# Token-shift gated scan branch and four rounds of top-two expert mixing

A Trainium2 kernel in Tile, and a series of changes to it. Each change is traced through the code, then its result is given.

The kernel normalises 4096 tokens in four units of T = 1024 columns, then runs four rounds in which `route` picks the top two of four experts and `w1_chunk` and `w2_chunk` apply them to `cur`. Weights are scaled by S = 1024, and weights and activations are split into fp16 high and low parts for the PE; ScalarE applies GELU and tanh, VectorE forms residuals and weighted sums, and the weights reach all partitions through a DRAM tile `row`. `w2_chunk` trails `w1_chunk` by LAG = 3 chunks, and from round 1 on the generator `filler` interleaves the scan branch, whose result `sT` is used by `finish`. Tile derives all semaphores from the tile accesses, and `issue_after` edges add a preferred order on single queues. PSUM is filled by two `ph` tiles of two banks each, two `py` banks and two `pm` banks.

## The inputs

The reference program's inputs, by name, type and shape:

~~~text
L0_attn_x: float32 [16, 256, 128]
L0_attn_x_r: float32 [1, 1, 128]
L0_attn_x_w: float32 [1, 1, 128]
L0_attn_x_k: float32 [1, 1, 128]
L0_attn_x_v: float32 [1, 1, 128]
L0_attn_x_a: float32 [1, 1, 128]
L0_attn_x_g: float32 [1, 1, 128]
L0_attn_W_r: float32 [128, 128]
L0_attn_W_w: float32 [128, 128]
L0_attn_W_k: float32 [128, 128]
L0_attn_W_v: float32 [128, 128]
L0_attn_W_a: float32 [128, 128]
L0_attn_W_g: float32 [128, 128]
L0_attn_W_out: float32 [128, 128]
L0_attn_b_out: float32 [128]
L0_attn_gn_w: float32 [128]
L0_attn_gn_b: float32 [128]
L0_ffn_Wg: float32 [4, 128, 4]
L0_ffn_bg: float32 [4, 4]
L0_ffn_W1: float32 [4, 128, 512]
L0_ffn_b1: float32 [4, 512]
L0_ffn_W2: float32 [4, 512, 128]
L0_ffn_b2: float32 [4, 128]
~~~

## The kernel

This version passes the check below.

~~~python
from contextlib import ExitStack, contextmanager
import concourse.bass as bass
import concourse.tile as tile
from concourse import mybir
from concourse.masks import make_identity
from concourse._compat import with_exitstack
F32 = mybir.dt.float32
F16 = mybir.dt.float16
I32 = mybir.dt.int32
AF = mybir.ActivationFunctionType
ALU = mybir.AluOpType
AX = mybir.AxisListType
PSUM = bass.MemoryType.PSUM
DRAM = bass.MemoryType.DRAM
P = 128
NTOK = 4096
SEQ = 256
D = 128
E = 4
FF = 512
NF = FF // P
R = 4
G = 16
H = 512
T = 2 * H
NU = NTOK // T
NB = T // SEQ
LEAD = 4
S = 1024.0
LN_EPS = 1e-5
GN_EPS = 0.00064
LAG = 3
BEHIND = 3
AHEAD = 4
WARM = 12
@with_exitstack
def mixer_moe(ctx: ExitStack, tc, x, xT, wmixT, mix, woutT, vec, wg, bg, w1, b1, w2, b2, outT):
    nc = tc.nc
    def pool(name, bufs, **kw):
        return ctx.enter_context(tc.tile_pool(name=name, bufs=bufs, **kw))
    const = pool("const", 1)
    dram = pool("dram", 2, space=DRAM)
    big = pool("big", 1)
    xs = pool("xs", 5)
    hid = pool("hid", LAG + 1)
    gel = pool("gel", 2)
    cwp = pool("cwp", 6)
    tmp = pool("tmp", 2)
    sm = pool("sm", 2)
    at = pool("at", 1)
    ps_h = pool("ps_h", 2, space=PSUM)
    ps_y = pool("ps_y", 2, space=PSUM)
    ps_m = pool("ps_m", 2, space=PSUM)
    nc.scalar.preload_act_table(AF.Gelu_apprx_tanh)
    idle = const.tile([P, H], F16, name="idle")
    nc.vector.memset(idle, 0.0)
    warm = ps_h.tile([P, T], F32, tag="ph", name="warm")
    for _ in range(WARM):
        nc.tensor.matmul(warm[:, :H], lhsT=idle[:, :P], rhs=idle, start=True, stop=True)
    xtok = x.rearrange("(u j p) d -> u p j d", p=P, j=4)
    xt = {}
    def load_x(i):
        xt[i] = tmp.tile([P, 4, D], F32, tag="xt", name=f"xt{i}", bufs=4)
        for k in ((0, 2), (2, 4)) if i == 0 else ((0, 4),):
            eng = nc.scalar if k == (2, 4) else nc.sync
            eng.dma_start(out=xt[i][:, slice(*k)], in_=xtok[i][:, slice(*k)])
    w1f, w2f = {}, {}
    def load_expert(e, eng):
        w1f[e] = tmp.tile([P, FF], F32, tag="w1f", name=f"w1f{e}")
        w2f[e] = tmp.tile([P, NF, D], F32, tag="w2f", name=f"w2f{e}")
        eng.dma_start(out=w1f[e], in_=w1[e])
        eng.dma_start(out=w2f[e], in_=w2[e].rearrange("(c p) h -> p c h", p=P))
    def loaded(name, src, eng, shape=None):
        t = const.tile(shape or list(src.shape), F32, name=name)
        eng.dma_start(out=t, in_=src)
        return t
    load_x(0)
    load_x(1)
    load_expert(0, nc.scalar)
    b1s = loaded("b1s", b1, nc.scalar)
    wgf = loaded("wgf", wg, nc.sync)
    bgb = loaded("bgb", bg.rearrange("r e -> (r e)").partition_broadcast(P), nc.sync, [P, R * E])
    bgb = bgb.rearrange("p (r e) -> p r e", e=E)
    b2f = loaded("b2f", b2, nc.sync)
    load_expert(1, nc.sync)
    load_x(2)
    load_x(3)
    wmf = loaded("wmf", wmixT, nc.sync)
    mixs = loaded("mixs", mix, nc.sync)
    wof = loaded("wof", woutT, nc.sync)
    vecs = loaded("vecs", vec, nc.sync)
    gn_w, gn_b = vecs[:, 1:2], vecs[:, 2:3]
    power = const.tile([P, 4], F32, name="power")
    nc.gpsimd.memset(power, -0.5)
    ident = const.tile([P, P], F32, name="ident")
    make_identity(nc, ident)
    above = const.tile([P, T // P, E, E], F32, name="above")
    nc.gpsimd.memset(above, 0.0)
    def split_w(hi, lo, src):
        nc.scalar.activation(hi, src, AF.Copy, scale=S)
        nc.vector.scalar_tensor_tensor(lo, src, S, hi, ALU.mult, ALU.subtract)
    w1h = const.tile([P, E, FF], F16, name="w1h")
    w1l = const.tile([P, E, FF], F16, name="w1l")
    w2h = const.tile([P, E, NF, D], F16, name="w2h")
    w2l = const.tile([P, E, NF, D], F16, name="w2l")
    wgs = const.tile([P, R, 2, E], F16, name="wgs")
    b2s = const.tile([P, E], F32, name="b2s")
    def prep_w1(e, part=slice(0, FF)):
        split_w(w1h[:, e, part], w1l[:, e, part], w1f[e][:, part])
    def prep_w2(e):
        split_w(w2h[:, e], w2l[:, e], w2f[e])
    def prep_gate():
        split_w(wgs[:, :, 0, :], wgs[:, :, 1, :], wgf)
    wmh = const.tile([P, 6, D], F16, name="wmh")
    wml = const.tile([P, 6, D], F16, name="wml")
    woh = const.tile([P, D], F16, name="woh")
    wol = const.tile([P, D], F16, name="wol")
    bo2 = const.tile([P, 1], F32, name="bo2")
    cmat = const.tile([P, P], F16, name="cmat")
    bq = const.tile([P, NB, P], F32, name="bq")
    upper = const.tile([P, 1], F32, name="upper")
    back = const.tile([P, NB, P], F16, name="back")
    def keep(t, pattern, base, sign):
        nc.gpsimd.affine_select(t, t, pattern=pattern, base=base, channel_multiplier=sign,
                                compare_op=ALU.is_ge, fill=0.0)
    def band(t, width):
        v = t.rearrange("p (g w) -> p g w", w=width)
        n = v.shape[1]
        nc.gpsimd.memset(t, 1.0)
        keep(v, [[-8, n], [0, width]], 0, 1)
        keep(v, [[8, n], [0, width]], 7, -1)
    def prep_branch():
        split_w(wmh, wml, wmf)
        split_w(woh, wol, wof)
        nc.vector.tensor_scalar(bo2, vecs[:, 0:1], 0.5, None, ALU.mult)
        blk = tmp.tile([P, P], F32, tag="w1f", name="blk")
        band(blk, 8)
        nc.vector.scalar_tensor_tensor(blk, blk, -1.0 / 8, ident, ALU.mult, ALU.add)
        nc.vector.tensor_scalar(cmat, blk, 0.5, None, ALU.mult)
        grp = tmp.tile([P, G], F32, tag="w2f", name="grp")
        band(grp, 1)
        nc.gpsimd.memset(bq, 0.0)
        for q in range(NB):
            for k in (32 * q, 32 * q + G):
                nc.vector.tensor_scalar(bq[:, q, k:k + G], grp, 1.0 / 8, None, ALU.mult)
        up = tmp.tile([P, NB], F32, tag="xt", name="up", bufs=4)
        nc.gpsimd.memset(up, -1.0)
        keep(up, [[-32, NB]], -G, 1)
        keep(up, [[32, NB]], 2 * G - 1, -1)
        nc.vector.tensor_reduce(upper, up, AX.X, ALU.add)
        nc.gpsimd.memset(back, 0.0)
        for q in range(NB):
            v = back[:, q].rearrange("p (g w) -> p g w", w=8)
            for k in (32 * q, 32 * q + G):
                nc.gpsimd.affine_select(v, v, pattern=[[-1, G], [0, 8]], base=-k, channel_multiplier=1,
                                        compare_op=ALU.not_equal, fill=1.0 / 256)
    def rsqrt(dst, v, n, name):
        sh = sm.tile([P, n], I32, tag="rs_i", name=f"{name}_i", bufs=1)
        y = sm.tile([P, n], F32, tag="rs_y", name=f"{name}_y", bufs=1)
        a = sm.tile([P, n], F32, tag="rs_a", name=f"{name}_a", bufs=1)
        nc.vector.tensor_scalar(sh, v.bitcast(I32), 1, None, ALU.logical_shift_right)
        nc.vector.tensor_scalar(y.bitcast(I32), sh, -1.0, float(0x5F3759DF), ALU.mult, ALU.add)
        for it in range(3):
            nc.vector.tensor_tensor(a, y, y, ALU.mult)
            nc.vector.scalar_tensor_tensor(a, a, -0.5, v, ALU.mult, ALU.mult)
            nc.vector.scalar_tensor_tensor(dst if it == 2 else y, a, 1.5, y, ALU.add, ALU.mult)
    def by_seq(ap):
        return ap.rearrange("p (b t) -> p b t", t=SEQ)
    cur = [big.tile([P, T], F32, name=f"cur{u}") for u in range(NU)]
    xn, split, cws, sT = {}, {}, {}, {}
    def new_split(r, u):
        split[r, u] = (xs.tile([P, T], F16, tag="xh", name=f"xh{r}_{u}"),
                       xs.tile([P, T], F16, tag="xl", name=f"xl{r}_{u}"))
    def seqs(u, c, n, shift=0):
        return xn[u][:, c // SEQ:(c + n) // SEQ, LEAD - shift:LEAD - shift + SEQ]
    def layer_norm(u, h):
        t = xt[2 * u + h]
        nm = f"{u}{h}"
        st = sm.tile([P, 4, 6], F32, tag="ln_st", name=f"lnst{nm}")
        mv = sm.tile([P, 4, 2], F32, tag="ln_mv", name=f"lnmv{nm}")
        for j in range(4):
            nc.vector.bn_stats(st[:, j, :], t[:, j, :])
        for j in range(4):
            nc.vector.bn_aggr(mv[:, j, :], st[:, j, :])
        rs = sm.tile([P, 4], F32, tag="ln_rs", name=f"lnrs{nm}")
        mark = nc.vector.tensor_scalar(rs, mv[:, :, 1], LN_EPS, None, ALU.add)
        nc.gpsimd.tensor_tensor(rs, rs, power, ALU.pow)
        yield [mark]
        pt = ps_m.tile([P, H], F32, tag="pm", name=f"pln{nm}")
        for j in range(4):
            mark = nc.vector.tensor_scalar(t[:, j, :], t[:, j, :], mv[:, j, 0:1], rs[:, j:j + 1],
                                    ALU.subtract, ALU.mult)
            turned = nc.tensor.transpose(pt[:, j * P:(j + 1) * P], t[:, j, :], ident)
        if h == 0:
            xn[u] = big.tile([P, NB, LEAD + SEQ], F32, tag=f"xn{u}", name=f"xn{u}")
            nc.gpsimd.memset(xn[u][:, :, 0:LEAD], 0.0)
            new_split(0, u)
        yield [mark, turned]
        hi, lo = (s[:, h * H:(h + 1) * H] for s in split[0, u])
        yield [nc.scalar.copy(hi, pt), nc.vector.tensor_tensor(lo, pt, hi, ALU.subtract)]
        nc.vector.tensor_copy(seqs(u, h * H, H), by_seq(pt))
    def route(r, u, c, n):
        nm = f"{r}_{u}_{c}"
        nt = n // P
        hi, lo = split[r, u]
        pl = ps_m.tile([P, H], F32, tag="pm", name=f"pl{nm}")
        w = wgs[:, r].rearrange("p k e -> p (k e)")
        for j in range(nt):
            o = pl[:, 8 * j:8 * j + 8]
            tok = slice(c + j * P, c + (j + 1) * P)
            nc.tensor.matmul(o, lhsT=hi[:, tok], rhs=w, start=True, stop=False)
            nc.tensor.matmul(o, lhsT=lo[:, tok], rhs=w, start=False, stop=True)
        def small(name, shape=(E,)):
            return sm.tile([P, nt, *shape], F32, tag=f"{name}{nt}", name=f"{name}{nm}", bufs=1)
        lg = small("lg")
        nc.vector.tensor_reduce(lg, pl[:, :nt * 8].rearrange("p (t k e) -> p t e k", k=2, e=E), AX.X, ALU.add)
        nc.vector.scalar_tensor_tensor(lg, lg, 1.0 / S, bgb[:, None, r, :].to_broadcast([P, nt, E]),
                                       ALU.mult, ALU.add)
        gt = above[:, :nt]
        for e in range(E):
            if e > 0:
                nc.vector.tensor_tensor(gt[:, :, e, 0:e], lg[:, :, 0:e],
                                        lg[:, :, e:e + 1].to_broadcast([P, nt, e]), ALU.is_ge)
            if e < E - 1:
                nc.vector.tensor_tensor(gt[:, :, e, e + 1:], lg[:, :, e + 1:],
                                        lg[:, :, e:e + 1].to_broadcast([P, nt, E - 1 - e]), ALU.is_gt)
        rank, o1, o2, df, dl = (small(k) for k in ("rank", "o1", "o2", "df", "dl"))
        nc.vector.tensor_reduce(rank, gt, AX.X, ALU.add)
        nc.vector.tensor_scalar(o1, rank, 0.0, None, ALU.is_equal)
        nc.vector.tensor_scalar(o2, rank, 1.0, None, ALU.is_equal)
        nc.vector.tensor_tensor(df, o1, o2, ALU.subtract)
        nc.vector.tensor_tensor(dl, df, lg, ALU.mult)
        d, th = small("d", ()), small("th", ())
        nc.vector.tensor_reduce(d, dl, AX.X, ALU.add)
        nc.scalar.activation(th, d, AF.Tanh, scale=0.5)
        nc.vector.tensor_tensor(o1, o1, o2, ALU.add)
        nc.vector.tensor_tensor(df, df, th[:, :, None].to_broadcast([P, nt, E]), ALU.mult)
        nc.vector.tensor_tensor(o1, o1, df, ALU.add)
        cw = sm.tile([P, E, nt], F32, tag=f"cw{nt}", name=f"cw{nm}")
        nc.vector.tensor_scalar(cw.rearrange("p e t -> p t e"), o1, 0.5 / S, None, ALU.mult)
        yield
        pc = ps_m.tile([P, H], F32, tag="pm", name=f"pc{nm}")
        nc.tensor.transpose(pc[:E * nt, :P], cw.rearrange("p e t -> p (e t)"), ident)
        cs = sm.tile([E * nt, P], F32, tag="cs", name=f"cs{nm}")
        nc.scalar.copy(cs, pc[:E * nt, :P])
        row = dram.tile([E * nt, P], F32, tag="row", name=f"row{nm}")
        nc.sync.dma_start(out=row, in_=cs)
        for e in range(E):
            cwb = cwp.tile([P, T], F32, tag="cwb", name=f"cwb{nm}_{e}")
            nc.sync.dma_start(out=cwb[:, :n],
                              in_=row[e * nt:(e + 1) * nt].rearrange("a b -> (a b)").partition_broadcast(P))
            for k in range(0, n, H):
                cws[r, u, c + k, e] = (cwb, k)
    def branch(u):
        def wide(tag, name, dt=F32, n=T, **kw):
            return at.tile([P, n], dt, tag=tag, name=f"{name}{u}", **kw)
        halves = [slice(h * H, (h + 1) * H) for h in range(2)]
        here = seqs(u, 0, T)
        xx = wide("x", "xx")
        nc.vector.tensor_tensor(by_seq(xx), seqs(u, 0, T, 1), here, ALU.subtract)
        yield
        def mixed(m):
            xm = wide("m", f"xm{m}_")
            hi = wide("mh", f"xmh{m}_", F16, bufs=2)
            lo = wide("ml", f"xml{m}_", F16, bufs=2)
            nc.vector.scalar_tensor_tensor(by_seq(xm), by_seq(xx), mixs[:, m:m + 1], here, ALU.mult, ALU.add)
            nc.scalar.copy(hi, xm)
            nc.vector.tensor_tensor(lo, xm, hi, ALU.subtract)
            return hi, lo
        def project(wh, wl, hi, lo, name):
            for h, cols in enumerate(halves):
                pp = ps_m.tile([P, H], F32, tag="pm", name=f"p{name}{u}{h}")
                nc.tensor.matmul(pp, lhsT=wh, rhs=hi[:, cols], start=True, stop=False)
                nc.tensor.matmul(pp, lhsT=wh, rhs=lo[:, cols], start=False, stop=False)
                nc.tensor.matmul(pp, lhsT=wl, rhs=hi[:, cols], start=False, stop=True)
                yield cols, pp
        a, b, c, tg = wide("a", "a"), wide("b", "k"), wide("c", "st"), wide("g", "tg")
        for m, what in ((4, "a"), (2, "k"), (3, "v"), (1, "w"), (0, "r"), (5, "g")):
            hi, lo = mixed(m)
            yield
            for cols, pp in project(wmh[:, m], wml[:, m], hi, lo, what):
                yield
                if what == "a":
                    nc.scalar.activation(a[:, cols], pp, AF.Tanh, scale=0.5 / S)
                elif what == "k":
                    nc.scalar.activation(b[:, cols], pp, AF.Tanh, scale=1.0 / S)
                elif what == "v":
                    nc.vector.scalar_tensor_tensor(a[:, cols], pp, 0.5 / S, a[:, cols], ALU.mult, ALU.mult)
                elif what == "w":
                    nc.scalar.activation(b[:, cols], pp, AF.Tanh, scale=-0.5 / S)
                elif what == "r":
                    nc.scalar.activation(b[:, cols], pp, AF.Tanh, scale=0.5 / S)
                else:
                    nc.scalar.activation(tg[:, cols], pp, AF.Tanh, scale=0.5 / S)
                yield
            if what == "k":
                nc.vector.scalar_tensor_tensor(a, a, 1.0, b, ALU.add, ALU.mult)
            elif what == "w":
                nc.vector.tensor_scalar(b, b, 0.5, 0.5, ALU.mult, ALU.add)
                for q in range(NB):
                    sq = slice(q * SEQ, (q + 1) * SEQ)
                    nc.vector.tensor_tensor_scan(c[:, sq], b[:, sq], a[:, sq], 0.0, ALU.mult, ALU.add)
            elif what == "r":
                nc.vector.scalar_tensor_tensor(c, b, 1.0, c, ALU.add, ALU.mult)
            yield
        hi = wide("mh", "ch", F16, bufs=2)
        lo = wide("ml", "cl", F16, bufs=2)
        nc.scalar.copy(hi, c)
        nc.vector.tensor_tensor(lo, c, hi, ALU.subtract)
        yield
        ct, sq = wide("a", "ct"), wide("b", "sq")
        for h, cols in enumerate(halves):
            pc = ps_m.tile([P, H], F32, tag="pm", name=f"pct{u}{h}")
            nc.tensor.matmul(pc, lhsT=cmat, rhs=hi[:, cols], start=True, stop=False)
            nc.tensor.matmul(pc, lhsT=cmat, rhs=lo[:, cols], start=False, stop=True)
            yield
            nc.scalar.copy(ct[:, cols], pc)
            nc.scalar.activation(sq[:, cols], pc, AF.Square)
            yield
        pv = ps_m.tile([P, H], F32, tag="pm", name=f"pv{u}")
        for q in range(NB):
            nc.tensor.matmul(pv[:, :SEQ], lhsT=bq[:, q], rhs=sq[:, q * SEQ:(q + 1) * SEQ],
                             start=q == 0, stop=q == NB - 1)
        yield
        ve, rs = wide("ve", "ve", n=SEQ), wide("rs", "rs", n=SEQ)
        nc.vector.tensor_scalar(ve, pv[:, :SEQ], GN_EPS, 1.0 / 65536, ALU.add, ALU.mult)
        rsqrt(rs, ve, SEQ, f"gn{u}")
        yield
        rh, rr = wide("rh", "rh", F16, SEQ), wide("rr", "rr", F16, SEQ)
        nc.vector.tensor_copy(rh, rs)
        nc.vector.scalar_tensor_tensor(rr, rh, upper, rs, ALU.mult, ALU.add)
        yield
        for h, cols in enumerate(halves):
            pb = ps_m.tile([P, H], F32, tag="pm", name=f"pb{u}{h}")
            for q in range(2):
                o = pb[:, q * SEQ:(q + 1) * SEQ]
                nc.tensor.matmul(o, lhsT=back[:, 2 * h + q], rhs=rr, start=True, stop=True)
            yield
            nc.vector.tensor_tensor(ct[:, cols], ct[:, cols], pb, ALU.mult)
            yield
        nc.scalar.activation(sq, ct, AF.Identity, scale=gn_w, bias=gn_b)
        nc.vector.scalar_tensor_tensor(ct, tg, 1.0, sq, ALU.add, ALU.mult)
        yield
        hi = wide("mh", "oh", F16, bufs=2)
        lo = wide("ml", "ol", F16, bufs=2)
        nc.scalar.copy(hi, ct)
        nc.vector.tensor_tensor(lo, ct, hi, ALU.subtract)
        yield
        sT[u] = big.tile([P, T], F32, tag=f"xn{u}", name=f"sT{u}")
        for cols, po in project(woh, wol, hi, lo, "o"):
            yield
            nc.scalar.activation(sT[u][:, cols], po, AF.Identity, scale=0.25 / S, bias=bo2)
            yield
    xr = {}
    def load_residual(u):
        xr[u] = tmp.tile([P, T], F32, tag="xr", name=f"xr{u}", bufs=2)
        nc.sync.dma_start(out=xr[u], in_=xT[:, u * T:(u + 1) * T])
    def finish(u, c, n):
        cols = slice(c, c + n)
        t = tmp.tile([P, T], F32, tag="yt", name=f"ft{u}_{c}", bufs=3)
        m = tmp.tile([P, T], F32, tag="yt", name=f"fm{u}_{c}", bufs=3)
        o = xr[u][:, cols]
        nc.scalar.activation(t[:, :n], cur[u][:, cols], AF.Tanh, scale=0.5)
        nc.vector.tensor_tensor(m[:, :n], cur[u][:, cols], sT[u][:, cols], ALU.mult)
        nc.vector.scalar_tensor_tensor(m[:, :n], t[:, :n], 1.0, m[:, :n], ALU.add, ALU.mult)
        nc.vector.tensor_tensor(o, o, m[:, :n], ALU.add)
        nc.sync.dma_start(out=outT[:, u * T + c:u * T + c + n], in_=o)
    runs = []
    for r in range(R):
        for u in range(NU):
            ends = (r, u) == (R - 1, NU - 1)
            runs += [(r, u, 0, H), (r, u, H, H)] if ends else [(r, u, 0, T)]
    chunks = [(k, e, f) for k in range(len(runs)) for e in range(E) for f in range(NF)]
    hidden, acc, marks = {}, {}, {}
    def w1_chunk(i):
        k, e, f = chunks[i]
        r, u, c, n = runs[k]
        hi, lo = split[r, u]
        ph = ps_h.tile([P, T], F32, tag="ph", name=f"ph{i}")
        fs = slice(f * P, (f + 1) * P)
        for m, (w, part) in enumerate(((w1h, hi), (w1l, hi), (w1h, lo))):
            for o in range(0, n, H):
                mark = nc.tensor.matmul(ph[:, o:o + H], lhsT=w[:, e, fs], rhs=part[:, c + o:c + o + H],
                                        start=m == 0, stop=m == 2)
        g = gel.tile([P, T], F32, tag="g", name=f"g{i}")
        ghi = hid.tile([P, T], F16, tag="hi", name=f"hi{i}")
        glo = hid.tile([P, T], F16, tag="lo", name=f"lo{i}")
        b = b1s[:, e, f:f + 1]
        for o, p in ((0, H), (H, H)) if i == 0 else ((0, n),):
            nc.scalar.activation(ghi[:, o:o + p], ph[:, o:o + p], AF.Gelu_apprx_tanh, scale=1.0 / S, bias=b)
            nc.scalar.activation(g[:, o:o + p], ph[:, o:o + p], AF.Gelu_apprx_tanh, scale=1.0 / S, bias=b)
        marks[i] = [mark, nc.vector.tensor_tensor(glo[:, :n], g[:, :n], ghi[:, :n], ALU.subtract)]
        hidden[i] = (ghi, glo)
    def w2_chunk(i):
        k, e, f = chunks[i]
        r, u, c, n = runs[k]
        hi, lo = hidden.pop(i)
        if f == 0:
            for o in range(0, n, H):
                acc[o] = ps_y.tile([P, H], F32, tag="py", name=f"py{i}_{o}")
        for m, (w, part) in enumerate(((w2h, hi), (w2h, lo), (w2l, hi))):
            for o in range(0, n, H):
                nc.tensor.matmul(acc[o], lhsT=w[:, e, f], rhs=part[:, o:o + H],
                                 start=f == 0 and m == 0, stop=f == NF - 1 and m == 2)
        if f < NF - 1:
            return
        cols = slice(c, c + n)
        t = tmp.tile([P, T], F32, tag="yt", name=f"yt{i}", bufs=3)
        cwb, off = cws[r, u, c, e]
        for o in range(0, n, H):
            nc.vector.scalar_tensor_tensor(t[:, o:o + H], acc[o], b2s[:, e:e + 1], cwb[:, off + o:off + o + H],
                                           ALU.add, ALU.mult)
        if r == 0 and e == 0:
            nc.vector.tensor_tensor(by_seq(cur[u][:, cols]), seqs(u, c, n), by_seq(t[:, :n]), ALU.add)
        else:
            nc.vector.tensor_tensor(cur[u][:, cols], cur[u][:, cols], t[:, :n], ALU.add)
        if e < E - 1:
            return
        if r == R - 1:
            finish(u, c, n)
            return
        if c == 0:
            new_split(r + 1, u)
        nh, nl = (s[:, cols] for s in split[r + 1, u])
        nc.scalar.copy(nh, cur[u][:, cols])
        nc.vector.tensor_tensor(nl, cur[u][:, cols], nh, ALU.subtract)
    def branches():
        for u in range(NU):
            yield from branch(u)
    due = {}
    def at_chunk(r, u, c, e, f, *what):
        k = next(j for j, run in enumerate(runs) if run[:3] == (r, u, c))
        due.setdefault((k, e, f), []).extend(what)
    @contextmanager
    def after(instructions):
        with ExitStack() as stack:
            for one in instructions:
                stack.enter_context(tc.issue_after(one.ins))
            yield
    def behind(chunks_back, what, *args):
        def run(i):
            with after(marks[max(0, i - chunks_back)]):
                what(*args)
        return run
    def in_steps(steps, r, u, c, *places, begun=0):
        for k, (e, f) in enumerate(places, begun):
            at_chunk(r, u, c, e, f, behind(BEHIND, next, steps, None) if k else lambda i: next(steps))
    filler = iter(())
    def start_branches():
        nonlocal filler
        filler = branches()
    def b2_scaled():
        nc.vector.tensor_scalar(b2s, b2f, S, None, ALU.mult)
    at_chunk(0, 0, 0, 0, 2, lambda i: b2_scaled(), lambda i: load_expert(2, nc.sync))
    at_chunk(0, 0, 0, 1, 1, lambda i: load_expert(3, nc.sync))
    at_chunk(0, 0, 0, 0, 1, lambda i: prep_w2(0))
    for k, (e, f) in enumerate(((0, 2), (0, 3), (1, 1), (1, 2), (2, 1), (2, 2))):
        at_chunk(0, 0, 0, e, f, behind(1, (prep_w1, prep_w2)[k % 2], 1 + k // 2))
    for u in range(1, NU):
        for h in range(2):
            in_steps(layer_norm(u, h), 0, u - 1, 0, (1 + h, 1), (1 + h, 2), (1 + h, 2), (1 + h, 2))
    for i in range(4, 2 * NU):
        at_chunk(0, i // 2 - 1, 0, 0, 0, lambda i, j=i: load_x(j))
    for k in range(1, R * NU):
        places = ((2, 2), (2, 3)) if k < NU else ((1, 3), (2, 3))
        in_steps(route(*divmod(k, NU), 0, T), *divmod(k - 1, NU), 0, *places)
    at_chunk(0, 2, 0, 0, 0, lambda i: prep_branch())
    at_chunk(1, 0, 0, 0, 0, lambda i: start_branches())
    for u in range(NU):
        at_chunk(R - 1, u, 0, 2, 2, lambda i, u=u: load_residual(u))
    first = layer_norm(0, 0)
    placed = []
    second = layer_norm(0, 1)
    ready = next(first)
    with after(ready):
        ready = next(second)
    with after(ready):
        prep_w1(0, slice(0, P))
        prep_w1(0, slice(P, FF))
    for steps in (first, second) * 2:
        with after(ready):
            ready = next(steps)
        placed.append(ready)
    with after(ready):
        for steps in (first, second):
            next(steps, None)
        prep_gate()
    steps = route(0, 0, 0, T)
    with after(ready):
        next(steps)
    in_steps(steps, 0, 0, 0, (0, 2), begun=1)
    for i in range(len(chunks) + LAG):
        if i < len(chunks):
            with after(placed[1]):
                w1_chunk(i)
            with after(ready):
                for what in due.pop(chunks[i], ()):
                    what(i)
        if i >= LAG:
            w2_chunk(i - LAG)
        if i < len(chunks):
            for _ in range(2 - i % 2):
                behind(AHEAD, next, filler, None)(i)
    assert next(filler, "end") == "end" and not due
def kernel(**inputs):
    import numpy as np
    import concourse.bacc as bacc
    from concourse.bass_utils import run_bass_kernel_spmd as run
    a = {k.removeprefix("L0_"): np.asarray(v) for k, v in inputs.items()}
    x = a["attn_x"].reshape(NTOK, D)
    feeds = {
        "x": x,
        "xT": x.T,
        "wmixT": np.stack([a[f"attn_W_{c}"].T for c in "rwkvag"], axis=1),
        "mix": np.stack([a[f"attn_x_{c}"].reshape(D) for c in "rwkvag"], axis=1),
        "woutT": a["attn_W_out"].T,
        "vec": np.stack([a["attn_b_out"], a["attn_gn_w"], a["attn_gn_b"]], axis=1),
        "wg": a["ffn_Wg"].transpose(1, 0, 2),
        "bg": a["ffn_bg"],
        "w1": a["ffn_W1"],
        "b1": a["ffn_b1"].reshape(E, NF, P).transpose(2, 0, 1),
        "w2": a["ffn_W2"],
        "b2": a["ffn_b2"].T,
    }
    nc = bacc.Bacc("TRN2", target_bir_lowering=False, num_devices=1)
    arrays, args = {}, []
    for name, v in feeds.items():
        v = np.ascontiguousarray(v)
        arrays[f"in_{name}"] = v
        args.append(nc.dram_tensor(f"in_{name}", v.shape, mybir.dt.from_np(v.dtype), kind="ExternalInput").ap())
    args.append(nc.dram_tensor("out_T", (D, NTOK), F32, kind="ExternalOutput").ap())
    with tile.TileContext(nc) as tc:
        mixer_moe(tc, *args)
    r = run(nc, [arrays], core_ids=[0])
    got = r.results[0]["out_T"]
    return np.ascontiguousarray(got.T).reshape(a["attn_x"].shape)
~~~

## The check

Each version is built for the chip and then run in the instruction-level simulator with its race detector on. The run must end, and the outputs must be finite and agree with the reference within bounds. A version can fail by a data race (a PSUM bank conflict among them), a semaphore race, a deadlock, NaN or inf, wrong values, a read of memory that it has not written, or a refusal by the build. The simulator fills memory that was never written with NaN and refuses most reads of bytes that still belong to an earlier tile. Tile gives a tile its slot at its first write; tiles of one tag take their slots in the order in which the code first writes them, while other ready work may be reordered; a deadlock over slots is found when the kernel is built.

## Change 1, to the kernel above

~~~diff
--- before.py
+++ after.py
@@ -368,7 +368,7 @@
     runs = []
     for r in range(R):
         for u in range(NU):
-            ends = (r, u) == (R - 1, NU - 1)
+            ends = (r, u) in ((0, 0), (R - 1, NU - 1))
             runs += [(r, u, 0, H), (r, u, H, H)] if ends else [(r, u, 0, T)]
     chunks = [(k, e, f) for k in range(len(runs)) for e in range(E) for f in range(NF)]
     hidden, acc, marks = {}, {}, {}
~~~

The run of round 0, unit 0 is split into two runs of H columns each, as the last run already is. Two things are to be checked: whether every column of `ph` that the `i == 0` activations in `w1_chunk` read has been written by that chunk's matmuls, and whether the six `cwb` slots can serve `route` for the next unit while the second half-run reads its own.

`runs[0]` is now `(0, 0, 0, H)`, so chunk 0 has `n` = 512. Its matmuls run under `for o in range(0, n, H)`, which yields `o` = 0 alone, and they write `ph[:, 0:512]`. The activation loop `((0, H), (H, H)) if i == 0 else ((0, n),)` tests `i` and not `n`, so its second pass reads `ph[:, 512:1024]`. The only earlier tile of tag `ph` is `warm`, which wrote `warm[:, :H]`. The first activation of that second pass, into `ghi`, therefore reads PSUM that no line has written. On a chip the numbers would be harmless, since `glo` and `w2_chunk` use only the first 512 columns; the simulator's rule is what breaks.

`route(0, 0, 0, T)` holds four `cwb` slots, and unit 1's `route` at chunk 11 takes the other two. Its third tile waits for `w2_chunk(19)` to read expert 0's weights in the second half-run. Chunks 12 to 19 need nothing of unit 1's weights, so this place holds. The read of `ph` in chunk 0 ends the run.

Verdict: it reads memory that it has not written, or goes out of bounds.

Result: the version read memory that it had not written, or went out of bounds.

~~~text
RuntimeError: Attempt to read data for psum tensor ph0_275 (id: 5) accessed memory that's uninitialized
~~~

## Change 2, to the kernel above

~~~diff
--- before.py
+++ after.py
@@ -242,7 +242,7 @@
         pc = ps_m.tile([P, H], F32, tag="pm", name=f"pc{nm}")
         nc.tensor.transpose(pc[:E * nt, :P], cw.rearrange("p e t -> p (e t)"), ident)
         cs = sm.tile([E * nt, P], F32, tag="cs", name=f"cs{nm}")
-        nc.scalar.copy(cs, pc[:E * nt, :P])
+        nc.scalar.activation(cs, pc[:E * nt, :P], AF.Copy, scale=0.5 / S)
         row = dram.tile([E * nt, P], F32, tag="row", name=f"row{nm}")
         nc.sync.dma_start(out=row, in_=cs)
         for e in range(E):
~~~

The copy of `pc` into `cs` in `route` becomes an `AF.Copy` activation with `scale=0.5 / S`. Two things are to be checked: whether the factor `0.5 / S` enters the combine weights exactly once between `o1` and `cwb`, and whether the activation reads only the rows of `pc` that the transpose wrote and fills every row of `cs` that the DMA to `row` takes.

`cw` is already written by `nc.vector.tensor_scalar(cw.rearrange("p e t -> p t e"), o1, 0.5 / S, None, ALU.mult)`, where `o1` holds 1 + th for the first choice and 1 - th for the second. The transpose through `ident` keeps that value, and the new activation multiplies it by `0.5 / S` again on the way to `cs`. `row` and `cwb` then carry 1 + th and 1 - th times 1/2048 squared. In `w2_chunk`, `acc[o]` and `b2s` carry the factor S = 1024 once, and the tanh form needs one half, so a single 1/2048 is due. Every expert contribution added to `cur` is 2048 times too small, in all four rounds.

`route` is called with `n` = T, so `nt` = 8 and `E * nt` = 32. The transpose writes `pc[:32, :P]`, the activation reads exactly those rows, and `cs` has 32 rows, all filled before the DMA to `row`. This place holds.

`cur` stays close to the normalised input `xn`, all numbers remain finite, and `finish` multiplies its output from a `cur` that lacks the expert sums: the values are wrong.

Verdict: it gives wrong values.

Result: the version gave wrong values.

~~~text
output 0 (16, 256, 128): relative error 1.146e-01 (under 2e-2 is asked for); farthest at (1, 26, 9): 4.203904628753662 for 6.360311508178711
~~~

## Change 3, to the kernel above

~~~diff
--- before.py
+++ after.py
@@ -224,25 +224,22 @@
             if e < E - 1:
                 nc.vector.tensor_tensor(gt[:, :, e, e + 1:], lg[:, :, e + 1:],
                                         lg[:, :, e:e + 1].to_broadcast([P, nt, E - 1 - e]), ALU.is_gt)
-        rank, o1, o2, df, dl = (small(k) for k in ("rank", "o1", "o2", "df", "dl"))
+        rank, top, df, dl = (small(k) for k in ("rank", "top", "df", "dl"))
         nc.vector.tensor_reduce(rank, gt, AX.X, ALU.add)
-        nc.vector.tensor_scalar(o1, rank, 0.0, None, ALU.is_equal)
-        nc.vector.tensor_scalar(o2, rank, 1.0, None, ALU.is_equal)
-        nc.vector.tensor_tensor(df, o1, o2, ALU.subtract)
+        nc.vector.tensor_scalar(top, rank, 0.0, None, ALU.is_equal)
+        nc.vector.scalar_tensor_tensor(df, rank, 1.0, top, ALU.is_equal, ALU.subtract)
         nc.vector.tensor_tensor(dl, df, lg, ALU.mult)
         d, th = small("d", ()), small("th", ())
         nc.vector.tensor_reduce(d, dl, AX.X, ALU.add)
         nc.scalar.activation(th, d, AF.Tanh, scale=0.5)
-        nc.vector.tensor_tensor(o1, o1, o2, ALU.add)
         nc.vector.tensor_tensor(df, df, th[:, :, None].to_broadcast([P, nt, E]), ALU.mult)
-        nc.vector.tensor_tensor(o1, o1, df, ALU.add)
         cw = sm.tile([P, E, nt], F32, tag=f"cw{nt}", name=f"cw{nm}")
-        nc.vector.tensor_scalar(cw.rearrange("p e t -> p t e"), o1, 0.5 / S, None, ALU.mult)
+        nc.vector.scalar_tensor_tensor(cw.rearrange("p e t -> p t e"), rank, 2.0, df, ALU.is_lt, ALU.add)
         yield
         pc = ps_m.tile([P, H], F32, tag="pm", name=f"pc{nm}")
         nc.tensor.transpose(pc[:E * nt, :P], cw.rearrange("p e t -> p (e t)"), ident)
         cs = sm.tile([E * nt, P], F32, tag="cs", name=f"cs{nm}")
-        nc.scalar.copy(cs, pc[:E * nt, :P])
+        nc.scalar.activation(cs, pc[:E * nt, :P], AF.Copy, scale=0.5 / S)
         row = dram.tile([E * nt, P], F32, tag="row", name=f"row{nm}")
         nc.sync.dma_start(out=row, in_=cs)
         for e in range(E):
@@ -398,8 +395,8 @@
         if f == 0:
             for o in range(0, n, H):
                 acc[o] = ps_y.tile([P, H], F32, tag="py", name=f"py{i}_{o}")
-        for m, (w, part) in enumerate(((w2h, hi), (w2h, lo), (w2l, hi))):
-            for o in range(0, n, H):
+        for o in range(0, n, H):
+            for m, (w, part) in enumerate(((w2h, hi), (w2h, lo), (w2l, hi))):
                 nc.tensor.matmul(acc[o], lhsT=w[:, e, f], rhs=part[:, o:o + H],
                                  start=f == 0 and m == 0, stop=f == NF - 1 and m == 2)
         if f < NF - 1:
~~~

`route` forms `df` and `cw` with fused operations on `rank` and scales by `0.5 / S` at `cs`, and `w2_chunk` issues all of a chunk's matmuls into one `acc[o]` before the next. Two things are to be checked: whether `df` times `th`, added to the selection and scaled, gives the same weights in `row`, and whether each `acc[o]` accumulates only its own matmuls, with one start, in the new order.

`top` is 1 where `rank` is 0, and `df` is (`rank` == 1) minus `top`, so it is -1 for the first choice, +1 for the second and 0 elsewhere. `d` sums `df` times `lg`, the second logit minus the first, and `th` has the opposite sign of the first-minus-second form. The product of `df` and `th` carries both negations, so it is +t for the first choice and -t for the second, with t the tanh of half the positive gap. `ALU.is_lt` with 2.0 gives 1 for ranks 0 and 1. `cw` holds 1 + t and 1 - t, and the activation into `cs` applies `0.5 / S` once, over all 32 rows.

Each `acc[o]` is a `[P, H]` F32 tile, 2 KiB per partition. The Trainium skill's page "PSUM — Partial Sum Buffer" states that a first matmul clears the written-bits of its whole 2 KiB bank, and each `acc[o]` fills one bank alone. Each gets 4 × 3 = 12 matmuls, with `start` only at `f == 0 and m == 0`, before its other eleven. `acc[0]` is still first written before `acc[H]`. Both places hold.

Verdict: it passes the check.

Result: the version passed the check.

## Change 4, to the kernel above

~~~diff
--- before.py
+++ after.py
@@ -491,16 +491,14 @@
     in_steps(steps, 0, 0, 0, (0, 2), begun=1)
     for i in range(len(chunks) + LAG):
         if i < len(chunks):
-            with after(placed[1]):
-                w1_chunk(i)
+            w1_chunk(i)
             with after(ready):
                 for what in due.pop(chunks[i], ()):
                     what(i)
         if i >= LAG:
             w2_chunk(i - LAG)
-        if i < len(chunks):
-            for _ in range(2 - i % 2):
-                behind(AHEAD, next, filler, None)(i)
+        for _ in range(1 if i % 2 else 2):
+            next(filler, None)
     assert next(filler, "end") == "end" and not due
 def kernel(**inputs):
     import numpy as np
~~~

The `issue_after` edges around `w1_chunk` and the `filler` steps are removed, and `filler` is also advanced in the last LAG iterations. Two things are to be checked: whether Tile can still order the first writes of the `pm` tiles that `branch`, `route` and `layer_norm` share so that every slot is freed, and whether `sT[u]` is written in the code before `finish` reads it.

`ps_m` has two slots. In round 0 unit 0's two `pln` tiles are open together, and both are read out by the final `tensor_copy` steps before `route` writes `pl`. Later units open and close each `pln` within one chunk's steps. `route` reads `pl` and `pc` in the step that writes them. `branch`, which starts at chunk 64, holds one `pm` tile across a `yield` and reads it in the next step before writing another. So the code never has more than two open, and every slot wait points to readers that stand earlier in the code. No circle can form. The `hi` and `lo` tiles of `w1_chunk` wait in the same way: they have four slots, and `w2_chunk(i - 4)`, which frees one for chunk i, comes in iteration i - 1. The removed edges carried no data; matmuls still wait for the `split` tiles they read.

`branch` has 55 yields, and the second half of `sT[u]` is written in step 55(u + 1). Three steps go to every two chunks, so `sT[0]` is complete in chunk 100 and `sT[3]`, step 220, in chunk 210. `finish` for unit 0 comes in iteration 210 and for unit 3 first in iteration 258. By the last three iterations the generator is exhausted, so `next(filler, None)` adds nothing. Both places hold.

Verdict: it passes the check.

Result: the version passed the check.

## Change 5, on top of change 3

~~~diff
--- before.py
+++ after.py
@@ -239,7 +239,7 @@
         pc = ps_m.tile([P, H], F32, tag="pm", name=f"pc{nm}")
         nc.tensor.transpose(pc[:E * nt, :P], cw.rearrange("p e t -> p (e t)"), ident)
         cs = sm.tile([E * nt, P], F32, tag="cs", name=f"cs{nm}")
-        nc.scalar.activation(cs, pc[:E * nt, :P], AF.Copy, scale=0.5 / S)
+        nc.scalar.copy(cs, pc[:E * nt, :P])
         row = dram.tile([E * nt, P], F32, tag="row", name=f"row{nm}")
         nc.sync.dma_start(out=row, in_=cs)
         for e in range(E):
~~~

The activation that scales `pc` by `0.5 / S` into `cs` becomes a plain `nc.scalar.copy`. Two things are to be checked: whether the factor S carried by `w2h`, `w2l` and `b2s`, and the half that the `tanh` form needs, are still divided out before `cur` is updated, and whether the copy fills every row of `cs` that the DMA to `row` reads.

`cw` is `(rank < 2) + df`, with `df` already multiplied by `th`, so the two chosen experts carry 1 + t and 1 - t. `w2h` plus `w2l`, and `b2s`, hold S = 1024 times their sources, and `w2_chunk` multiplies `acc[o]` plus `b2s` by `cwb` with no other factor. In the version it starts from, `0.5 / S` at `cs` was the only factor that undid this; the `1.0 / S` in `lg` concerns logits alone. Each expert sum now enters `cur` 2048 times too large.

The growth repeats each round, since GELU passes large positive inputs on. Where the experts return an eighth of their input, a value of 1 becomes 1 + 256 = 257 after round 0, which fp16 holds, and 257 × 257 = 66049 after round 1. The largest finite fp16 is 65504, so there `nc.scalar.copy(nh, cur[u][:, cols])` writes infinities into the `xh` tile of `split[2, 0]`, unit 0 being the first to end round 1. A gain as small as a fiftieth would still overflow by the copy into `split[3, 0]`, since 2048 / 50 cubed is above 68000.

The copy itself reads the 32 rows that the transpose wrote and fills all 32 of `cs`. That place holds; the lost factor makes the kernel's numbers non-finite.

Verdict: it produces NaN or inf.

Result: the version produced NaN or inf.

~~~text
NonfiniteError: xh2_0_2590 has 8743 nonfinite elements, 6.670379638671875%
~~~

## Change 6, to the kernel above

~~~diff
--- before.py
+++ after.py
@@ -368,7 +368,7 @@
     runs = []
     for r in range(R):
         for u in range(NU):
-            ends = (r, u) == (R - 1, NU - 1)
+            ends = (r, u) in ((0, 0), (R - 1, NU - 1))
             runs += [(r, u, 0, H), (r, u, H, H)] if ends else [(r, u, 0, T)]
     chunks = [(k, e, f) for k in range(len(runs)) for e in range(E) for f in range(NF)]
     hidden, acc, marks = {}, {}, {}
@@ -381,14 +381,13 @@
         for m, (w, part) in enumerate(((w1h, hi), (w1l, hi), (w1h, lo))):
             for o in range(0, n, H):
                 mark = nc.tensor.matmul(ph[:, o:o + H], lhsT=w[:, e, fs], rhs=part[:, c + o:c + o + H],
-                                        start=m == 0, stop=m == 2)
+                                 start=m == 0, stop=m == 2)
         g = gel.tile([P, T], F32, tag="g", name=f"g{i}")
         ghi = hid.tile([P, T], F16, tag="hi", name=f"hi{i}")
         glo = hid.tile([P, T], F16, tag="lo", name=f"lo{i}")
         b = b1s[:, e, f:f + 1]
-        for o, p in ((0, H), (H, H)) if i == 0 else ((0, n),):
-            nc.scalar.activation(ghi[:, o:o + p], ph[:, o:o + p], AF.Gelu_apprx_tanh, scale=1.0 / S, bias=b)
-            nc.scalar.activation(g[:, o:o + p], ph[:, o:o + p], AF.Gelu_apprx_tanh, scale=1.0 / S, bias=b)
+        nc.scalar.activation(ghi[:, :n], ph[:, :n], AF.Gelu_apprx_tanh, scale=1.0 / S, bias=b)
+        nc.scalar.activation(g[:, :n], ph[:, :n], AF.Gelu_apprx_tanh, scale=1.0 / S, bias=b)
         marks[i] = [mark, nc.vector.tensor_tensor(glo[:, :n], g[:, :n], ghi[:, :n], ALU.subtract)]
         hidden[i] = (ghi, glo)
     def w2_chunk(i):
~~~

The run of round 0, unit 0 is split into two half-width runs, and each GELU activation in `w1_chunk` covers `:n` for every chunk. Two things are to be checked: whether the six `cwb` slots can serve the next unit's `route` while the second half-run still reads its weights, and whether the activations read only columns of `ph` that the same chunk's matmuls wrote.

`route(0, 0, 0, T)` fills four `cwb` tiles and enters each in `cws` for columns 0 and H, so both half-runs find their weights. Unit 1's `route` writes its four at chunk 11. Two take the free slots; the third waits for unit 0's expert 0 tile, last read by `w2_chunk(19)` in the second half-run, and the fourth for expert 1's, last read by `w2_chunk(23)`. Chunks 12 to 23 use `split[0, 0]`, weights and `hidden`, none of it from unit 1's `route`, whose tiles are first read by `w2_chunk(35)`. The next sync-queue loads, `load_x(4)` and `load_x(5)`, come in the code at chunk 32, so nothing those chunks need stands behind the waiting DMA. The slots free themselves.

In a half-run `n` is 512: the matmuls take `o` = 0 and write `ph[:, 0:512]`, and both activations read `ph[:, :n]`, the same columns. In a full run `o` is 0 and 512, all 1024 columns are written, and `:n` covers them. `glo` is formed over `:n`, and `w2_chunk` reads `hi` and `lo` only up to `n`. Both places hold.

Verdict: it passes the check.

Result: the version passed the check.

## Change 7, on top of change 3

~~~diff
--- before.py
+++ after.py
@@ -224,10 +224,11 @@
             if e < E - 1:
                 nc.vector.tensor_tensor(gt[:, :, e, e + 1:], lg[:, :, e + 1:],
                                         lg[:, :, e:e + 1].to_broadcast([P, nt, E - 1 - e]), ALU.is_gt)
-        rank, top, df, dl = (small(k) for k in ("rank", "top", "df", "dl"))
+        rank, o1, o2, df, dl = (small(k) for k in ("rank", "o1", "o2", "df", "dl"))
         nc.vector.tensor_reduce(rank, gt, AX.X, ALU.add)
-        nc.vector.tensor_scalar(top, rank, 0.0, None, ALU.is_equal)
-        nc.vector.scalar_tensor_tensor(df, rank, 1.0, top, ALU.is_equal, ALU.subtract)
+        nc.vector.tensor_scalar(o1, rank, 0.0, None, ALU.is_equal)
+        nc.vector.tensor_scalar(o2, rank, 1.0, None, ALU.is_equal)
+        nc.vector.tensor_tensor(df, o1, o2, ALU.subtract)
         nc.vector.tensor_tensor(dl, df, lg, ALU.mult)
         d, th = small("d", ()), small("th", ())
         nc.vector.tensor_reduce(d, dl, AX.X, ALU.add)
~~~

`route` again builds `o1` and `o2` from `rank` and takes `df` as their difference, while `cw` is still formed from `rank` and `df`. Two things are to be checked: whether `df` times `th` has the sign that the sum into `cw` needs, and whether every tile that the remaining lines of `route` read is still defined and written.

`o1` is 1 where `rank` is 0 and `o2` is 1 where `rank` is 1, so `df` is +1 for the first choice, -1 for the second and 0 for the other two experts. `d` sums `df` times `lg`, the first logit minus the second, which is never negative, and `th` is the tanh of half of it. Multiplying `df` by `th` gives +th for the first choice and -th for the second. `cw` adds (`rank` < 2), so the weights are 1 + th and 1 - th, and the activation into `cs` multiplies them by `0.5 / S`. The larger logit gets the larger weight, and the two add to 1/S.

`top` was read only by the line that formed `df`, and that line is gone with it. The tuple defines `rank`, `o1`, `o2`, `df` and `dl`; `rank` is written by the reduction over `gt`, `o1` and `o2` by the two comparisons, `df` and `dl` before `d`. The line for `cw` reads `rank` and `df`, both written above it. `o1` and `o2` have tags of their own in `sm`, so they share no slot with `rank` or `df`. Both places hold.

Verdict: it passes the check.

Result: the version passed the check.
